# A change to a kernel

A Trainium2 kernel in raw Bass for eight cores. Each change is traced through the code before it is run; then its result is given, and at the end why.

## The inputs

From the reference program:

~~~python
kernel_name = 'mk_prb_d1_jaxref_1024_a6f9cf'
def setup_inputs(seed: int = 0):
    np.random.seed(seed)
    _w = jnp.asarray
    def _L0_attn_setup():
        import jax, jax.numpy as jnp
        import numpy as np
        D_MODEL = 1024
        N_HEADS = 16
        HEAD_DIM = D_MODEL // N_HEADS
        B, N = (4, 4096)
        EPS = 1e-06
        def _feature_map(x):
            return jnp.where(x > 0, x + 1.0, jnp.exp(x))
        key = jax.random.key(seed)
        ks = jax.random.split(key, 9)
        s = 1.0 / np.sqrt(D_MODEL)
        return {'x': jax.random.normal(ks[0], (B, N, D_MODEL), jnp.float32), 'Wq': jax.random.normal(ks[1], (D_MODEL, D_MODEL), jnp.float32) * s, 'bq': jax.random.normal(ks[2], (D_MODEL,), jnp.float32) * 0.02, 'Wk': jax.random.normal(ks[3], (D_MODEL, D_MODEL), jnp.float32) * s, 'bk': jax.random.normal(ks[4], (D_MODEL,), jnp.float32) * 0.02, 'Wv': jax.random.normal(ks[5], (D_MODEL, D_MODEL), jnp.float32) * s, 'bv': jax.random.normal(ks[6], (D_MODEL,), jnp.float32) * 0.02, 'Wo': jax.random.normal(ks[7], (D_MODEL, D_MODEL), jnp.float32) * s, 'bo': jax.random.normal(ks[8], (D_MODEL,), jnp.float32) * 0.02}
    _L0_attn_in = _L0_attn_setup()
    def _L0_ffn_setup():
        import jax, jax.numpy as jnp
        import numpy as np
        DIM = 1024
        DEPTH = 7
        PAR = 8
        N_NODES = 2 ** (DEPTH + 1) - 1
        WIDTH = PAR * N_NODES
        key = jax.random.key(seed)
        k1, k2, k3, k4 = jax.random.split(key, 4)
        init_k = float(np.sqrt(1.0 / DIM))
        init_k2 = float(np.sqrt(1.0 / ((DEPTH + 1) * PAR)))
        oldx = jax.random.normal(k1, (4, 2048, DIM), dtype=jnp.float32)
        W_in = jax.random.uniform(k2, (WIDTH, DIM), jnp.float32, -init_k, init_k)
        b_in = jax.random.uniform(k3, (WIDTH,), jnp.float32, -init_k, init_k)
        W_out = jax.random.uniform(k4, (DIM, WIDTH), jnp.float32, -init_k2, init_k2)
        return {'oldx': oldx, 'W_in': W_in, 'b_in': b_in, 'W_out': W_out}
    _L0_ffn_in = _L0_ffn_setup()
    _d = {
        "L0_attn_x": _L0_attn_in["x"],
        "L0_attn_Wq": _L0_attn_in["Wq"],
        "L0_attn_bq": _L0_attn_in["bq"],
        "L0_attn_Wk": _L0_attn_in["Wk"],
        "L0_attn_bk": _L0_attn_in["bk"],
        "L0_attn_Wv": _L0_attn_in["Wv"],
        "L0_attn_bv": _L0_attn_in["bv"],
        "L0_attn_Wo": _L0_attn_in["Wo"],
        "L0_attn_bo": _L0_attn_in["bo"],
        "L0_ffn_W_in": _L0_ffn_in["W_in"],
        "L0_ffn_b_in": _L0_ffn_in["b_in"],
        "L0_ffn_W_out": _L0_ffn_in["W_out"],
    }
    _x0 = _d["L0_attn_x"]
    _d["L0_attn_x"] = jax.random.normal(jax.random.fold_in(jax.random.key(seed), 1), (16, 2048, 1024), dtype=_x0.dtype)
    del _x0
    return _d
~~~

## The kernel

This version passes the check below.

~~~python
import numpy as np
import ml_dtypes
import concourse.bass as bass
import concourse.mybir as mybir
from concourse.bass_utils import run_bass_kernel_spmd
F32 = mybir.dt.float32
BF16 = mybir.dt.bfloat16
AF = mybir.ActivationFunctionType
ALU = mybir.AluOpType
NCORES = 8
D = 1024
SEQ = 2048
TPB = 16
NB = 2
NT = TPB * NB
NG = 4
GROUPS = NB * NG
NH = 16
PAR = 8
NNODES = 255
NF = 4
TD = 6
EPS_LN = 1e-5
EPS_AT = 1e-6
SET_LN = "natural_log_exp_and_others"
SET_SILU = "silu_and_others"
def _chunk_col(tree, node):
    if node < 15:
        return 0, 15 * tree + node
    bits = []
    while node > 30:
        bits.append(node % 2 == 0)
        node = (node - 1) // 2
    chunk = 1
    for right in reversed(bits):
        chunk = 2 * chunk + int(right)
    return chunk, 16 * tree + node - 15
def _path_tables():
    path = np.zeros((128, 256), dtype=np.float32)
    thr = np.full((128, 2), -0.5, dtype=np.float32)
    for tree in range(PAR):
        for node in range(31):
            chunk, col = _chunk_col(tree, node)
            n = node
            rights = 0
            while n > 0:
                up = (n - 1) // 2
                right = n == 2 * up + 2
                path[_chunk_col(tree, up)[1], 128 * chunk + col] = 1.0 if right else -1.0
                rights += int(right)
                n = up
            thr[col, chunk] = rights - 0.5
    return path, thr
def ring_table():
    order = []
    take = order.append
    for g in range(GROUPS):
        for pr in range(4):
            if g == 1 and pr == 2:
                take(("bd", g, 0))
            take(("q", g, pr))
        for p in range(PAR):
            take(("l", g, p))
            if g == NG:
                take(("m", g, p))
        for i in range(4):
            take(("o", g, i))
    return {key: ((2 + k) % 3, order[k - 3] if k >= 3 else None) for k, key in enumerate(order)}
def build_nc():
    nc = bass.Bass("TRN2", target_bir_lowering=False)
    def din(name, shape):
        return nc.dram_tensor(name, shape, F32, kind="ExternalInput").ap()
    x_d = din("x", [NT * 128, D])
    y_d = nc.dram_tensor("y", [NT * 128, D], F32, kind="ExternalOutput").ap()
    wq_d = din("wqt", [D, D])
    wk_d = din("wkt", [D, D])
    wv_d = din("wvt", [D, D])
    wo_d = din("wot", [D, D])
    win_d = din("wint", [D, 2048])
    wout_d = din("woutt", [2048, D])
    bk_d = din("bk", [1, D])
    bv_d = din("bv", [2, 512])
    bcol_d = din("bcol", [128, 24])
    nrm_d = nc.dram_tensor("nrm", [128, 512], F32, kind="Internal").ap()
    path_np, thr_np = _path_tables()
    ident_d = nc.inline_tensor(np.eye(128, dtype=ml_dtypes.bfloat16), name="identc").ap()
    path_d = nc.inline_tensor(path_np.astype(ml_dtypes.bfloat16), name="pathc").ap()
    thr_d = nc.inline_tensor(thr_np, name="thrc").ap()
    def sb(name, cols, dt):
        return nc.alloc_sbuf_tensor(name, [128, cols], dt).ap()
    s_kvw = sb("s_kvw", 16384, BF16)
    s_wq = sb("s_wq", 8192, BF16)
    s_wo = sb("s_wo", 8192, BF16)
    s_win = sb("s_win", 16384, BF16)
    s_xnt = [sb(f"s_xnt{g}", 4096, BF16) for g in range(GROUPS)]
    s_x = [sb(f"s_x{i}", D, F32) for i in range(3)]
    s_phi = sb("s_phi", 4096, BF16)
    s_msk = sb("s_msk", 8192, BF16)
    s_xn = [sb(f"s_xn{i}", D, BF16) for i in range(2)]
    s_ident = sb("s_ident", 128, BF16)
    s_path = sb("s_path", 256, BF16)
    s_kb = [sb(f"s_kb{b}", 64, BF16) for b in range(NB)]
    s_rn3 = sb("s_rn3", 1024, F32)
    s_bv = sb("s_bv", 512, F32)
    s_thr = sb("s_thr", 2, F32)
    s_bcol = sb("s_bcol", 24, F32)
    s_bq1 = sb("s_bq1", 8, F32)
    s_nb = sb("s_nb", 16, F32)
    s_cns = sb("s_cns", 3, F32)
    s_st = [sb(f"s_st{i}", 12, F32) for i in range(2)]
    s_mv = [sb(f"s_mv{i}", 2, F32) for i in range(2)]
    s_rs = [sb(f"s_rs{i}", 2, F32) for i in range(2)]
    s_wk = s_kvw[:, 0:8192]
    s_wv = s_kvw[:, 8192:16384]
    s_wout = s_kvw
    s_bk1 = s_phi[:, 0:2048].bitcast(F32)
    s_e = s_phi[:, 2048:3072]
    s_phik = [s_msk[:, 0:1024], s_msk[:, 1024:2048]]
    s_v = [s_msk[:, 2048:3104], s_msk[:, 3104:4160]]
    s_kf = s_msk[:, 4160:6208].bitcast(F32)
    s_kvs = s_msk[:, 7152:8192].bitcast(F32)
    kvs3 = s_kvs.rearrange("p (j m) -> p j m", j=8)
    f_x = [s_wq[:, 2048 * i:2048 * (i + 1)].bitcast(F32) for i in range(NF)]
    f_kf = [s_win[:, 2048 * i:2048 * (i + 1)].bitcast(F32) for i in range(NF)]
    f_phik = [s_win[:, 8192 + 1024 * i:8192 + 1024 * (i + 1)] for i in range(NF)]
    f_xn = [s_win[:, 12288 + 1024 * i:12288 + 1024 * (i + 1)] for i in range(NF)]
    f_v = [s_wo[:, 1056 * i:1056 * (i + 1)] for i in range(NF)]
    f_e = [s_wo[:, 4224 + 1024 * i:4224 + 1024 * (i + 1)] for i in range(2)]
    s_bd = [s_phi[:, 3072:4096], s_xn[0]]
    s_tmp = [s_rn3[:, 0:512], s_msk[:, 5120:6144].bitcast(F32)]
    s_dec = s_msk[:, 1536:2048]
    s_sil = [s_xn[1], s_bv.bitcast(BF16)]
    SCALED = (2, 0, 1, 3)
    s_nrm = s_rn3[:, 0:512]
    def rn_of(g, pr):
        if g == 0:
            k = SCALED.index(pr)
            return s_kvw[:, 8192 + 2048 * k:8192 + 2048 * (k + 1)].bitcast(F32)
        if pr < 2:
            return s_xnt[g - 1][:, 2048 * pr:2048 * (pr + 1)].bitcast(F32)
        return s_msk[:, 6144:8192].bitcast(F32) if pr == 2 else s_rn3
    pp = [nc.alloc_psum_tensor(f"p{i}", [128, 1024], F32).ap() for i in range(4)]
    ppb = [p.bitcast(BF16) for p in pp]
    def bank(i):
        return pp[i // 2][:, 512 * (i % 2):512 * (i % 2 + 1)]
    def bank_b(i):
        return ppb[i // 2][:, 1024 * (i % 2):1024 * (i % 2 + 1)]
    def heads(buf):
        return buf.rearrange("p (h j) -> p h j", h=NH)
    def x_of(t):
        return f_x[t] if t < NF else s_x[(t - NF) % 3]
    def xn_of(t):
        return f_xn[t] if t < NF else s_xn[t % 2]
    def kf_of(t):
        return f_kf[t] if t < NF else s_kf
    def e_of(t):
        return f_e[t % 2] if t < NF else s_e
    def phik_of(t):
        return f_phik[t] if t < NF else s_phik[t % 2]
    def v_of(t):
        return f_v[t] if t < NF else s_v[t % 2]
    def xnt3(t):
        return s_xnt[t // 4].rearrange("p (c j) -> p c j", c=8)[
            :, :, 128 * (t % 4):128 * (t % 4 + 1)]
    ring = ring_table()
    def sem(name):
        return nc.semaphore(name).__enter__()
    d_xf = [sem(f"d_xf{t}") for t in range(NF)]
    d_x = [sem(f"d_x{i}") for i in range(3)]
    d_y = [sem(f"d_y{i}") for i in range(3)]
    d_xt = [sem(f"d_xt{i}") for i in range(2)]
    d_ident, d_bk, d_bv, d_cst = sem("d_ident"), sem("d_bk"), sem("d_bv"), sem("d_cst")
    d_wk = [sem(f"d_wk{c}") for c in range(8)]
    d_wv = [sem(f"d_wv{c}") for c in range(8)]
    d_wo, d_wq, d_win = sem("d_wo"), sem("d_wq"), sem("d_win")
    d_wout = [sem(f"d_wout{i}") for i in range(5)]
    d_nrm = sem("d_nrm")
    d_rn = [sem(f"d_rn{pr}") for pr in range(4)]
    v_cns, v_st, v_mv, v_xn = sem("v_cns"), sem("v_st"), sem("v_mv"), sem("v_xn")
    v_kf, v_phik, v_bk1, v_bq1 = sem("v_kf"), sem("v_phik"), sem("v_bk1"), sem("v_bq1")
    v_kb, v_tmp, v_bd, v_bdt = sem("v_kb"), sem("v_tmp"), sem("v_bd"), sem("v_bdt")
    a_ln, a_rs, a_xt, a_e = sem("a_ln"), sem("a_rs"), sem("a_xt"), sem("a_e")
    a_v, a_kvs, a_m = sem("a_v"), sem("a_kvs"), sem("a_m")
    t_xt, t_k, t_v, t_kv = sem("t_xt"), sem("t_k"), sem("t_v"), sem("t_kv")
    t_bdt, t_m = sem("t_bdt"), sem("t_m")
    g_zero = sem("g_zero")
    t_q, t_n, t_l, t_c, t_oa, t_o = (sem(n) for n in ("t_q", "t_n", "t_l", "t_c", "t_oa", "t_o"))
    a_q, a_nl, a_rn, a_silu = sem("a_q"), sem("a_nl"), sem("a_rn"), sem("a_silu")
    v_qmin, v_phi, v_qn, v_dec = sem("v_qmin"), sem("v_phi"), sem("v_qn"), sem("v_dec")
    v_on, v_rt, v_lf, v_msk, v_y = (sem(n) for n in ("v_on", "v_rt", "v_lf", "v_msk", "v_y"))
    v_nb = sem("v_nb")
    def loads_x(s):
        return 16 * ((s - NF) // 3 + 1)
    def buf_x(s):
        return (s - NF) % 3
    def stores_y(s):
        return 16 * (1 + sum(1 for r in range(NT, s) if buf_x(r) == buf_x(s)))
    def chunk_of(c):
        return s_msk[:, 512 * c:512 * (c + 1)]
    LOADS_WO = 16 * 8
    def xt_ready(eng, t):
        if t < TD:
            eng.wait_ge(a_xt, t + 1)
        else:
            eng.wait_ge(d_xt[t % 2], 16 * ((t - TD) // 2 + 1))
    def prog_sync():
        Y = nc.sync
        for t in range(NF):
            Y.dma_start(out=f_x[t], in_=x_d[128 * t:128 * (t + 1), :]).then_inc(d_xf[t], 16)
        def load_x(s):
            t = s % NT
            Y.dma_start(out=s_x[buf_x(s)], in_=x_d[128 * t:128 * (t + 1), :]).then_inc(
                d_x[buf_x(s)], 16)
        Y.wait_ge(d_wk[3], 16)
        Y.dma_start(out=s_bk1, in_=bass.AP(tensor=bk_d.tensor, offset=bk_d.offset,
                                           ap=[[0, 128], [1, D]])).then_inc(d_bk, 16)
        Y.wait_ge(d_wk[7], 16)
        load_x(NF)
        Y.wait_ge(d_wv[3], 16)
        load_x(NF + 1)
        Y.wait_ge(d_wv[6], 16)
        load_x(NF + 2)
        Y.dma_start(out=s_path, in_=path_d).then_inc(d_cst, 16)
        Y.dma_start(out=s_thr, in_=thr_d).then_inc(d_cst, 16)
        Y.dma_start(out=s_bcol, in_=bcol_d).then_inc(d_cst, 16)
        for a in range(2):
            Y.dma_start(out=s_bv[64 * a:64 * a + 64, :],
                        in_=bass.AP(tensor=bv_d.tensor, offset=bv_d.offset + 512 * a,
                                    ap=[[0, 64], [1, 512]])).then_inc(d_bv, 16)
        for t in range(NF, NT):
            Y.wait_ge(v_xn, t + 1)
            if t >= TD:
                Y.dma_start_transpose(out=xnt3(t), in_=s_xn[t % 2]).then_inc(d_xt[t % 2], 16)
            load_x(t + 3)
        def spread_n(g):
            Y.wait_ge(a_rn, g + 1)
            Y.dma_start(out=nrm_d, in_=s_nrm).then_inc(d_nrm, 16)
            Y.wait_ge(d_nrm, 16 * (g + 1))
            for pr in SCALED:
                for a in range(2):
                    row = 64 * (pr % 2) + 2 * (pr // 2) + a
                    Y.dma_start(
                        out=rn_of(g, pr)[64 * a:64 * a + 64, :].rearrange("p (h j) -> p h j", h=2),
                        in_=bass.AP(tensor=nrm_d.tensor, offset=nrm_d.offset + 512 * row,
                                    ap=[[0, 64], [32 * 512, 2], [1, 512]])).then_inc(d_rn[pr], 16)
        for t in range(NT - 1):
            if t % 4 == 0:
                spread_n(t // 4)
            Y.wait_ge(v_y, t + 1)
            Y.dma_start(out=y_d[128 * t:128 * (t + 1), :], in_=s_x[buf_x(NT + t)]).then_inc(
                d_y[buf_x(NT + t)], 16)
            if t + 3 < NT:
                Y.wait_ge(d_y[buf_x(NT + t)], stores_y(NT + t))
                load_x(NT + t + 3)
        t = NT - 1
        for half in range(2):
            c = slice(512 * half, 512 * (half + 1))
            Y.wait_ge(v_y, NT + half)
            Y.dma_start(out=y_d[128 * t:128 * (t + 1), c],
                        in_=s_x[buf_x(NT + t)][:, c]).then_inc(d_y[buf_x(NT + t)], 16)
        for s in range(2 * NT - 3, 2 * NT):
            Y.wait_ge(d_y[buf_x(s)], stores_y(s) + (16 if s == 2 * NT - 1 else 0))
    def prog_pool():
        G = nc.gpsimd
        G.wait_ge(d_xf[0], 16)
        for s_w, w_d, ds in ((s_wk, wk_d, d_wk), (s_wv, wv_d, d_wv)):
            for c in range(8):
                G.dma_start(out=s_w[:, 1024 * c:1024 * (c + 1)],
                            in_=w_d[128 * c:128 * (c + 1), :]).then_inc(ds[c], 16)
        def load_chunk(s_w, w_d, d_w, c, cols):
            G.dma_start(out=s_w[:, cols * c:cols * (c + 1)],
                        in_=w_d[128 * c:128 * (c + 1), :]).then_inc(d_w, 16)
        def load_w(s_w, w_d, d_w, n):
            G.dma_start(out=s_w.rearrange("p (c j) -> p c j", c=n),
                        in_=w_d.rearrange("(c p) j -> p c j", p=128)).then_inc(d_w, 16)
        G.wait_ge(t_kv, NF)
        G.memset(s_kb[0], 0.0)
        G.memset(s_bd[0], 0.0).then_inc(g_zero, 1)
        n = 0
        for t in range(TD, TD + 24):
            G.wait_ge(d_xt[t % 2], 16 * ((t - TD) // 2 + 1))
            while 3 * n < 4 * (t - TD + 1):
                c = n % 8
                if n < 8:
                    load_chunk(s_wo, wo_d, d_wo, c, 1024)
                elif n < 16:
                    load_chunk(s_wq, wq_d, d_wq, c, 1024)
                else:
                    h = 1024 * (n // 8 - 2)
                    G.dma_start(out=s_win[:, 2048 * c + h:2048 * c + h + 1024],
                                in_=win_d[128 * c:128 * (c + 1), h:h + 1024]).then_inc(d_win, 16)
                n += 1
        G.wait_ge(t_v, NT)
        load_w(s_wout[:, 0:8192], wout_d[0:1024, :], d_wout[0], 8)
        G.wait_ge(v_bd, 1)
        G.wait_ge(d_xt[0], 16 * (NT - TD) // 2)
        G.memset(s_kb[1], 0.0)
        G.memset(s_bd[1], 0.0).then_inc(g_zero, 1)
        for k in range(4):
            G.wait_ge(v_qn, k + 1)
            load_w(s_wout[:, 8192 + 2048 * k:8192 + 2048 * (k + 1)],
                   wout_d[1024 + 256 * k:1024 + 256 * (k + 1), :], d_wout[1 + k], 2)
        G.wait_ge(t_oa, 4 * NG)
        for c in range(8):
            load_chunk(s_wo, wo_d, d_wo, c, 1024)
    def prog_act():
        S = nc.scalar
        S.dma_start(out=s_ident, in_=ident_d).then_inc(d_ident, 16)
        S.preload_act_table_set(SET_LN)
        S.wait_ge(v_cns, 1)
        def rstd(t):
            k = t % 2
            S.wait_ge(v_mv, t + 1)
            S.activation(s_rs[k][:, 0:1], s_mv[k][:, 1:2], AF.Ln,
                         bias=s_cns[:, 0:1]).then_inc(a_ln, 1)
            S.wait_ge(a_ln, t + 1)
            S.activation(s_rs[k][:, 1:2], s_rs[k][:, 0:1], AF.Exp, scale=-0.5).then_inc(a_rs, 1)
        def copy_xt(t, bk):
            S.wait_ge(t_xt, t + 1)
            S.copy(xnt3(t), bank_b(bk).rearrange("p (c j) -> p c j", c=8)).then_inc(a_xt, 1)
        def exp_k(t):
            S.wait_ge(v_kf, t + 1)
            done = t - 1 if t < NF else t
            if done > 0:
                S.wait_ge(v_phik, done)
            S.activation(e_of(t), kf_of(t), AF.Exp, bias=s_cns[:, 2:3]).then_inc(a_e, 1)
        def copy_v(t, slot):
            S.wait_ge(t_v, t + 1)
            if t >= NF + 2:
                S.wait_ge(t_kv, t - 1)
            S.copy(heads(v_of(t))[:, :, 0:64],
                   pp[slot].rearrange("p (h j) -> p h j", h=NH)).then_inc(a_v, 1)
        def save_kv(b):
            S.wait_ge(t_kv, TPB * (b + 1))
            if b > 0:
                S.wait_ge(v_bd, b)
            src = pp[3].rearrange("p (b r) -> p b r", b=2)[:, :, 0:264].rearrange(
                "p b (j m) -> p b j m", j=4)[:, :, :, 0:65]
            S.copy(s_kvs.rearrange("p (b j m) -> p b j m", b=2, j=4), src).then_inc(a_kvs, 1)
        def copy_m(n, j, half, bk):
            S.wait_ge(t_m, n + 1)
            S.copy(s_wo[:, 1024 * j + 512 * half:1024 * j + 512 * (half + 1)],
                   bank(bk)).then_inc(a_m, 1)
        for t in range(NF):
            rstd(t)
            if t > 0:
                copy_xt(t - 1, 2 * (t - 1))
        copy_xt(NF - 1, 2 * (NF - 1))
        for t in range(NF):
            exp_k(t)
        rstd(NF)
        for t in range(NF):
            copy_v(t, t)
            if t == 2:
                copy_xt(NF, 0)
        rstd(NF + 1)
        for t in range(NF, NT):
            if t == TPB:
                save_kv(0)
            if t + 1 < TD:
                copy_xt(t + 1, 4)
            exp_k(t)
            r = t - TPB - 4
            if 0 <= r < 8:
                copy_m(2 * r, r, 0, 5)
            if t + 2 < NT:
                rstd(t + 2)
            copy_v(t, 1)
            if 0 <= r < 8:
                copy_m(2 * r + 1, r, 1, 5)
        def exp_q(g, pr):
            slot = ring["q", g, pr][0]
            for h in range(2):
                j = 2 * pr + h
                S.wait_ge(t_q, 8 * g + j + 1)
                if g == 0 and j == 0:
                    S.wait_ge(v_phik, NT)
                S.activation(s_phi[:, 512 * j:512 * (j + 1)], pp[slot][:, 512 * h:512 * (h + 1)],
                             AF.Exp, bias=s_bcol[:, j:j + 1]).then_inc(a_q, 1)
        def recip_n(g):
            S.wait_ge(t_n, g + 1)
            S.activation(s_nrm, bank(6), AF.Ln, bias=s_cns[:, 1:2]).then_inc(a_nl, 1)
            S.wait_ge(a_nl, g + 1)
            S.activation(s_nrm, s_nrm, AF.Exp, scale=-1.0).then_inc(a_rn, 1)
        def silu(g, p):
            slot = ring["l", g, p][0]
            k = 8 * g + p
            if k >= 2:
                S.wait_ge(v_msk, k - 1)
            for ab in range(2):
                c = 2 * p + ab
                if c == 0:
                    S.wait_ge(v_dec, g + 1)
                else:
                    S.wait_ge(t_l, 16 * g + c + 1)
                S.activation(s_sil[p % 2][:, 512 * ab:512 * (ab + 1)],
                             pp[slot][:, 512 * ab:512 * (ab + 1)], AF.Silu,
                             bias=s_bcol[:, 8 + c:9 + c]).then_inc(a_silu, 1)
        for g in range(GROUPS):
            exp_q(g, 0)
            if g == 0:
                save_kv(1)
            for pr in range(1, 4):
                exp_q(g, pr)
            recip_n(g)
            S.preload_act_table_set(SET_SILU)
            for p in range(PAR):
                if g == 0 and p == 0:
                    S.wait_ge(d_xt[1], 16 * (NT - TD) // 2)
                if g == 0 and p == 1:
                    S.wait_ge(v_bd, 2)
                silu(g, p)
                if g == NG:
                    slot = ring["m", g, p][0]
                    for half in range(2):
                        S.wait_ge(t_m, 16 + 2 * p + half + 1)
                        S.copy(s_wo[:, 1024 * p + 512 * half:1024 * p + 512 * (half + 1)],
                               bank(2 * slot + half)).then_inc(a_m, 1)
            if g < GROUPS - 1:
                S.preload_act_table_set(SET_LN)
    def prog_vec():
        V = nc.vector
        V.memset(s_cns[:, 0:1], EPS_LN)
        V.memset(s_cns[:, 1:2], 1e-18)
        V.memset(s_cns[:, 2:3], -1.0)
        for buf in f_v + s_v[:1]:
            V.memset(heads(buf)[:, :, 64:65], 1.0)
        V.memset(heads(s_v[1])[:, :, 64:65], 1.0).then_inc(v_cns, 1)
        def ln_stats(t):
            k, x = t % 2, x_of(t)
            if t < NF:
                V.wait_ge(d_xf[t], 16)
            else:
                V.wait_ge(d_x[buf_x(t)], loads_x(t))
            V.bn_stats(s_st[k][:, 0:6], x[:, 0:512])
            V.bn_stats(s_st[k][:, 6:12], x[:, 512:1024]).then_inc(v_st, 1)
            V.wait_ge(v_st, t + 1)
            if t >= 2:
                V.wait_ge(a_rs, t - 1)
            V.bn_aggr(s_mv[k], s_st[k]).then_inc(v_mv, 1)
        def ln_apply(t):
            k = t % 2
            V.wait_ge(a_rs, t + 1)
            if NF + 2 <= t < TD + 2:
                V.wait_ge(t_xt, t - 1)
            elif t >= TD + 2:
                V.wait_ge(d_xt[k], 16 * ((t - TD) // 2))
            V.tensor_scalar(xn_of(t), x_of(t), s_mv[k][:, 0:1], s_rs[k][:, 1:2],
                            ALU.subtract, ALU.mult).then_inc(v_xn, 1)
        def add_bk(t, slot):
            V.wait_ge(t_k, t + 1)
            if t > NF:
                V.wait_ge(v_phik, t)
            V.tensor_tensor(kf_of(t), pp[slot], s_bk1, ALU.add).then_inc(v_kf, 1)
        def max_k(t):
            V.wait_ge(a_e, t + 1)
            if t >= NF + 2:
                V.wait_ge(t_kv, t - 1)
            V.scalar_tensor_tensor(phik_of(t), e_of(t), 1.0, kf_of(t),
                                   ALU.min, ALU.max).then_inc(v_phik, 1)
        def build_kb(b):
            kb3 = s_kb[b].rearrange("p (j f) -> p j f", f=4)
            V.wait_ge(a_kvs, b + 1)
            V.wait_ge(g_zero, b + 1)
            for a in range(2):
                p = slice(64 * a, 64 * a + 64)
                V.tensor_copy(kb3[p, 0:4, a:a + 1], kvs3[p, 0:4, 64:65])
                i = V.tensor_copy(kb3[p, 4:8, 2 + a:3 + a], kvs3[p, 4:8, 64:65])
            i.then_inc(v_kb, 1)
        def build_bd(b):
            bd3 = s_bd[b].rearrange("p (j f) -> p j f", j=8)
            tmp = s_tmp[b].rearrange("p (j m) -> p j m", j=8)
            V.tensor_tensor(tmp, s_bv.rearrange("p (j m) -> p j m", j=8),
                            kvs3[:, :, 64:65].broadcast_to([128, 8, 64]),
                            ALU.mult).then_inc(v_tmp, 1)
            V.wait_ge(v_tmp, b + 1)
            V.tensor_tensor(bd3[0:64, :, 0:64], tmp[0:64], kvs3[0:64, :, 0:64], ALU.add)
            V.tensor_tensor(bd3[64:128, :, 64:128], tmp[64:128], kvs3[64:128, :, 0:64],
                            ALU.add).then_inc(v_bd, 1)
        for t in range(NF):
            ln_stats(t)
            ln_apply(t)
        V.wait_ge(d_bk, 16)
        V.tensor_scalar(s_bk1, s_bk1, 1.0, None, ALU.add).then_inc(v_bk1, 1)
        V.wait_ge(v_bk1, 1)
        for t in range(NF):
            add_bk(t, t)
        for t in range(NF):
            max_k(t)
        for t in (NF, NF + 1):
            ln_stats(t)
            ln_apply(t)
        for t in range(NF, NT):
            add_bk(t, 0)
            if t + 2 < NT:
                ln_stats(t + 2)
            max_k(t)
            if t + 2 < NT:
                ln_apply(t + 2)
            if t == TPB:
                V.wait_ge(d_cst, 48)
                V.tensor_scalar(s_bq1, s_bcol[:, 0:8], 1.0, None, ALU.add).then_inc(v_bq1, 1)
                V.tensor_scalar(s_nb, s_bcol[:, 8:24], -1.0, None, ALU.mult).then_inc(v_nb, 1)
                V.wait_ge(v_nb, 1)
            if t == TPB + 1:
                build_kb(0)
            if t == TPB + 2:
                V.wait_ge(d_bv, 32)
                build_bd(0)
            if t == TPB + 3:
                V.wait_ge(t_bdt, 1)
                V.tensor_copy(s_bd[0], bank_b(5)).then_inc(v_bdt, 1)
        def phi_q(g, pr):
            slot = ring["q", g, pr][0]
            for h in range(2):
                j = 2 * pr + h
                k = 8 * g + j + 1
                pt, ph = pp[slot][:, 512 * h:512 * (h + 1)], s_phi[:, 512 * j:512 * (j + 1)]
                V.wait_ge(a_q, k)
                V.tensor_scalar(ph, ph, 1.0, None, ALU.min).then_inc(v_qmin, 1)
                V.wait_ge(v_qmin, k)
                V.scalar_tensor_tensor(ph, pt, s_bq1[:, j:j + 1], ph, ALU.add,
                                       ALU.max).then_inc(v_phi, 1)
        def scale_phi(g, pr):
            rn, ph = rn_of(g, pr), s_phi[:, 1024 * pr:1024 * (pr + 1)]
            V.wait_ge(d_rn[pr], 32 * (g + 1))
            V.scalar_tensor_tensor(ph, rn, 1.0 / EPS_AT, ph, ALU.min,
                                   ALU.mult).then_inc(v_qn, 1)
        def dec(g):
            slot = ring["l", g, 0][0]
            V.wait_ge(t_l, 16 * g + 1)
            V.tensor_scalar(s_dec, pp[slot][:, 0:512], s_bcol[:, 8:9],
                            0.0, ALU.add, ALU.is_gt).then_inc(v_dec, 1)
        def top(g, c):
            V.wait_ge(t_c, 2 * g + 2 - c)
            V.tensor_scalar(chunk_of(c), pp[3][:, 512 * c:512 * (c + 1)], s_thr[:, c:c + 1], None,
                            ALU.is_ge).then_inc(v_on, 1)
        def right(g, c):
            slot = ring["l", g, c // 2][0]
            V.wait_ge(a_silu, 16 * g + c + 1)
            if c == 1:
                V.wait_ge(v_on, 2 * g + 1)
                V.wait_ge(t_c, 2 * g + 2)
            elif c % 2 == 0:
                V.wait_ge(v_lf, 7 * g + c // 2)
                if c == 6 and g > 0:
                    V.wait_ge(v_qn, 4 * g + 1)
            V.scalar_tensor_tensor(chunk_of(2 * c + 1), pp[slot][:, 512 * (c % 2):512 * (c % 2 + 1)],
                                   s_nb[:, c:c + 1], chunk_of(c), ALU.is_gt,
                                   ALU.mult).then_inc(v_rt, 1)
        def left(g, c):
            V.wait_ge(v_rt, 7 * g + c)
            V.tensor_tensor(chunk_of(2 * c), chunk_of(c), chunk_of(2 * c + 1),
                            ALU.subtract).then_inc(v_lf, 1)
        def mask(g, p):
            k = 8 * g + p
            V.wait_ge(a_silu, 16 * g + 2 * p + 2)
            if p == 0:
                V.wait_ge(v_on, 2 * g + 2)
            V.wait_ge(v_lf, 7 * g + min(2 * p + 1, 7))
            if p == 0:
                m = s_msk[0:127, 0:512]
                V.tensor_tensor(m, m, s_sil[0][0:127, 0:512], ALU.mult)
                m = s_msk[:, 512:1024]
                V.tensor_tensor(m, m, s_sil[0][:, 512:1024], ALU.mult).then_inc(v_msk, 1)
            else:
                m = s_msk[:, 1024 * p:1024 * (p + 1)]
                V.tensor_tensor(m, m, s_sil[p % 2], ALU.mult).then_inc(v_msk, 1)
        def add_y(t, slot):
            s = NT + t
            V.wait_ge(t_o, t + 1)
            V.wait_ge(d_x[buf_x(s)], loads_x(s))
            V.tensor_tensor(s_x[buf_x(s)], pp[slot], s_x[buf_x(s)], ALU.add).then_inc(v_y, 1)
        for g in range(GROUPS):
            phi_q(g, 0)
            phi_q(g, 1)
            if g == 1:
                slot = ring["bd", g, 0][0]
                V.wait_ge(t_bdt, 2)
                V.tensor_copy(s_bd[1], bank_b(2 * slot)).then_inc(v_bdt, 1)
            phi_q(g, 2)
            phi_q(g, 3)
            dec(g)
            if g == 0:
                build_kb(1)
                build_bd(1)
            top(g, 1)
            right(g, 1)
            left(g, 1)
            top(g, 0)
            mask(g, 0)
            for p in range(1, 4):
                if p == 3:
                    scale_phi(g, 2)
                    if g == 0:
                        scale_phi(g, 0)
                for c in (2 * p, 2 * p + 1):
                    right(g, c)
                if g == 0 and p == 3:
                    scale_phi(g, 1)
                    scale_phi(g, 3)
                for c in (2 * p, 2 * p + 1):
                    left(g, c)
                mask(g, p)
            for p, pr in ((4, 0), (5, 1), (6, 3)):
                if g > 0:
                    scale_phi(g, pr)
                mask(g, p)
            mask(g, 7)
            for i_ in range(4):
                t = 4 * g + i_
                slot = ring["o", g, i_][0]
                if t < NT - 1:
                    add_y(t, slot)
            if g == GROUPS - 1:
                x = s_x[buf_x(2 * NT - 1)]
                V.wait_ge(d_x[buf_x(2 * NT - 1)], loads_x(2 * NT - 1))
                for half in range(2):
                    c = slice(512 * half, 512 * (half + 1))
                    V.wait_ge(t_o, NT + half)
                    V.tensor_tensor(x[:, c], pp[slot][:, c], x[:, c], ALU.add).then_inc(v_y, 1)
    def prog_pe():
        T = nc.tensor
        def transpose_xn(t, bk):
            T.wait_ge(v_xn, t + 1)
            pb, xn = bank_b(bk), xn_of(t)
            for c in range(8):
                i = T.transpose(pb[:, 128 * c:128 * (c + 1)], xn[:, 128 * c:128 * (c + 1)],
                                s_ident)
            i.then_inc(t_xt, 1)
        def proj(t, slot, s_w, chunks):
            g, q = t // 4, t % 4
            for c in chunks:
                for half in range(2):
                    i = T.matmul(pp[slot][:, 512 * half:512 * (half + 1)],
                                 s_xnt[g][:, 512 * c + 128 * q:512 * c + 128 * (q + 1)],
                                 s_w[:, 1024 * c + 512 * half:1024 * c + 512 * (half + 1)],
                                 start=(c == 0), stop=(c == 7))
            return i
        def kv(t):
            first, last = t % TPB == 0, t % TPB == TPB - 1
            phik, v = phik_of(t), heads(v_of(t))
            T.wait_ge(v_phik, t + 1)
            T.wait_ge(a_v, t + 1)
            if t == 0:
                T.wait_ge(a_v, NF)
            if t == TPB:
                T.wait_ge(a_kvs, 1)
            for h in range(NH):
                a, j = h % 2, h // 2
                c0 = 512 * (j // 4) + 66 * (j % 4)
                i = T.matmul(pp[3][64 * a:64 * a + 64, c0:c0 + 65], phik[:, 64 * h:64 * h + 64],
                             v[:, h, 0:65], start=(first and j % 4 == 0),
                             stop=(last and j % 4 == 3), tile_position=(0, 64 * a))
            i.then_inc(t_kv, 1)
        def transpose_bd(b, bk):
            T.wait_ge(v_bd, b + 1)
            pb = bank_b(bk)
            for j in range(8):
                i = T.transpose(pb[:, 128 * j:128 * (j + 1)], s_bd[b][:, 128 * j:128 * (j + 1)],
                                s_ident)
            i.then_inc(t_bdt, 1)
        def make_m(b, j, half, bk):
            T.matmul(bank(bk), s_bd[b][:, 128 * j:128 * (j + 1)],
                     s_wo[:, 1024 * j + 512 * half:1024 * j + 512 * (half + 1)],
                     start=True, stop=True).then_inc(t_m, 1)
        def first(s_w, d_w, c, tiles):
            T.wait_ge(d_w[c], 16)
            for t in tiles:
                i = proj(t, t, s_w, (c,))
            return i
        def warm(n):
            for _ in range(n):
                T.transpose(bank_b(7)[:, 0:128], s_ident, s_ident)
        T.wait_ge(d_ident, 16)
        warm(36)
        transpose_xn(0, 0)
        warm(8)
        T.wait_ge(a_xt, 1)
        first(s_wk, d_wk, 0, (0,))
        transpose_xn(1, 2)
        first(s_wk, d_wk, 1, (0,))
        T.wait_ge(a_xt, 2)
        for c in (0, 1):
            first(s_wk, d_wk, c, (1,))
        transpose_xn(2, 4)
        first(s_wk, d_wk, 2, (0, 1))
        T.wait_ge(a_xt, 3)
        for c in (0, 1, 2):
            first(s_wk, d_wk, c, (2,))
        transpose_xn(3, 6)
        first(s_wk, d_wk, 3, (0, 1, 2))
        T.wait_ge(a_xt, 4)
        for c in range(4):
            first(s_wk, d_wk, c, (3,))
        for c in range(4, 7):
            first(s_wk, d_wk, c, range(NF))
        for t in range(NF):
            first(s_wk, d_wk, 7, (t,)).then_inc(t_k, 1)
        for t in (0, 1):
            T.wait_ge(v_kf, t + 1)
            for c in (0, 1):
                first(s_wv, d_wv, c, (t,))
        first(s_wv, d_wv, 2, (0, 1))
        T.wait_ge(v_kf, 3)
        for c in (0, 1, 2):
            first(s_wv, d_wv, c, (2,))
        first(s_wv, d_wv, 3, (0, 1, 2))
        T.wait_ge(v_kf, 4)
        for c in range(4):
            first(s_wv, d_wv, c, (3,))
        for c in (4, 5):
            first(s_wv, d_wv, c, range(NF))
        for t in range(NF):
            first(s_wv, d_wv, 6, (t,))
            first(s_wv, d_wv, 7, (t,)).then_inc(t_v, 1)
            if t == 2:
                T.wait_ge(a_v, 1)
                transpose_xn(NF, 0)
        for t in range(NF, NT):
            xt_ready(T, t)
            if t > NF:
                T.wait_ge(v_kf, t)
            proj(t, 0, s_wk, range(8)).then_inc(t_k, 1)
            for r in (range(NF) if t == NF else [t - 1]):
                kv(r)
            if t + 1 < TD:
                T.wait_ge(a_v, NF)
                if t > NF:
                    T.wait_ge(a_xt, t + 1)
                transpose_xn(t + 1, 4)
            r = t - TPB - 4
            if 0 <= r < 8:
                if r == 0:
                    T.wait_ge(v_bdt, 1)
                    T.wait_ge(d_wo, LOADS_WO)
                else:
                    T.wait_ge(a_m, 2 * r)
                make_m(0, r, 0, 5)
            T.wait_ge(a_v, t)
            proj(t, 1, s_wv, range(8)).then_inc(t_v, 1)
            if 0 <= r < 8:
                T.wait_ge(a_m, 2 * r + 1)
                make_m(0, r, 1, 5)
            if t == TPB + 3:
                T.wait_ge(a_v, NF)
                transpose_bd(0, 5)
        def slot_free(key):
            slot, before = ring[key]
            if before is None:
                T.wait_ge((v_kf, a_v, a_m)[slot], (NT, NT, 16)[slot])
                return slot
            kind, g, n = before
            if kind == "q":
                T.wait_ge(v_phi, 8 * g + 2 * n + 2)
            elif kind == "l":
                if n < 4:
                    T.wait_ge(v_rt, 7 * g + 2 * n + 1)
                else:
                    T.wait_ge(a_silu, 16 * g + 2 * n + 2)
            elif kind == "m":
                T.wait_ge(a_m, 16 + 2 * n + 2)
            elif kind == "bd":
                T.wait_ge(v_bdt, 2)
            else:
                T.wait_ge(v_y, 4 * g + n + 1)
            return slot
        def q_pair(g, pr):
            slot = slot_free(("q", g, pr))
            for h in range(2):
                j = 2 * pr + h
                for c in range(8):
                    i = T.matmul(pp[slot][:, 512 * h:512 * (h + 1)],
                                 s_wq[:, 1024 * c + 128 * j:1024 * c + 128 * (j + 1)],
                                 s_xnt[g][:, 512 * c:512 * (c + 1)],
                                 start=(c == 0), stop=(c == 7))
                i.then_inc(t_q, 1)
        def norm(g):
            b = g // NG
            if g > 0:
                T.wait_ge(v_on, 2 * g)
            else:
                T.wait_ge(a_kvs, 2)
            if g % NG == 0:
                T.wait_ge(v_kb, b + 1)
            T.wait_ge(v_phi, 8 * g + 8)
            for j in range(8):
                q = j % 4
                i = T.matmul(pp[3][32 * q:32 * q + 32, 0:512], s_kb[b][:, 4 * j:4 * j + 32],
                             s_phi[:, 512 * j:512 * (j + 1)], start=(j < 4), stop=(j >= 4),
                             tile_position=(0, 32 * q))
            i.then_inc(t_n, 1)
        def logits(g, p):
            slot = slot_free(("l", g, p))
            for ab in range(2):
                c0 = 256 * p + 128 * ab
                for c in range(8):
                    i = T.matmul(pp[slot][:, 512 * ab:512 * (ab + 1)],
                                 s_win[:, 2048 * c + c0:2048 * c + c0 + 128],
                                 s_xnt[g][:, 512 * c:512 * (c + 1)],
                                 start=(c == 0), stop=(c == 7))
                i.then_inc(t_l, 1)
        def counts(g):
            T.wait_ge(a_nl, g + 1)
            T.wait_ge(v_dec, g + 1)
            for c in (1, 0):
                T.matmul(pp[3][:, 512 * c:512 * (c + 1)], s_path[:, 128 * c:128 * (c + 1)], s_dec,
                         start=True, stop=True).then_inc(t_c, 1)
        def out_attn(g, i_, slot, halves):
            for j in range(8):
                if i_ == 0:
                    if j % 2 == 0:
                        T.wait_ge(v_qn, 4 * g + SCALED.index(j // 2) + 1)
                    if g % NG == 0:
                        T.wait_ge(a_m, 16 * (g // NG) + 2 * j + 2)
                for half in halves:
                    i = T.matmul(pp[slot][:, 512 * half:512 * (half + 1)],
                                 s_phi[:, 512 * j + 128 * i_:512 * j + 128 * (i_ + 1)],
                                 s_wo[:, 1024 * j + 512 * half:1024 * j + 512 * (half + 1)],
                                 start=(j == 0), stop=False)
            return i
        def out_ffn(g, i_, slot, halves):
            for n in range(16):
                if g == 0 and i_ == 0 and n >= 8 and n % 2 == 0:
                    T.wait_ge(d_wout[n // 2 - 3], 16)
                if i_ == 0 and n % 2 == 0:
                    T.wait_ge(v_msk, 8 * g + n // 2 + 1)
                for half in halves:
                    i = T.matmul(pp[slot][:, 512 * half:512 * (half + 1)],
                                 s_msk[:, 512 * n + 128 * i_:512 * n + 128 * (i_ + 1)],
                                 s_wout[:, 1024 * n + 512 * half:1024 * n + 512 * (half + 1)],
                                 start=False, stop=(n == 15))
            return i
        for g in range(GROUPS):
            b = g // NG
            if g == 0:
                T.wait_ge(d_wq, 16 * 8)
            if g == NG:
                xt_ready(T, NT - 1)
                xt_ready(T, NT - 2)
            q_pair(g, 0)
            if g == 0:
                kv(NT - 1)
            q_pair(g, 1)
            if g == 1:
                transpose_bd(1, 2 * slot_free(("bd", g, 0)))
            q_pair(g, 2)
            q_pair(g, 3)
            if g == 0:
                T.wait_ge(d_win, 16 * 16)
            logits(g, 0)
            norm(g)
            for p in range(PAR):
                if p > 0:
                    logits(g, p)
                if p == 1:
                    counts(g)
                if g == NG:
                    slot = slot_free(("m", g, p))
                    if p == 0:
                        T.wait_ge(v_bdt, 2)
                        T.wait_ge(d_wo, 2 * LOADS_WO)
                    for half in range(2):
                        make_m(1, p, half, 2 * slot + half)
            for i_ in range(4):
                slot = slot_free(("o", g, i_))
                if 4 * g + i_ < NT - 1:
                    out_attn(g, i_, slot, (0, 1)).then_inc(t_oa, 1)
                    if g == 0 and i_ == 0:
                        T.wait_ge(d_wout[0], 16)
                    out_ffn(g, i_, slot, (0, 1)).then_inc(t_o, 1)
                else:
                    for half in range(2):
                        out_attn(g, i_, slot, (half,))
                        out_ffn(g, i_, slot, (half,)).then_inc(t_o, 1)
    prog_sync()
    prog_pool()
    prog_act()
    prog_vec()
    prog_pe()
    return nc
def _prepare(inputs):
    f = {k: np.asarray(v, dtype=np.float32) for k, v in inputs.items()}
    x = f["L0_attn_x"]
    win, bin_, wout = f["L0_ffn_W_in"], f["L0_ffn_b_in"], f["L0_ffn_W_out"]
    wint = np.zeros((D, 16, 128), dtype=np.float32)
    woutt = np.zeros((16, 128, D), dtype=np.float32)
    bcol = np.zeros((128, 24), dtype=np.float32)
    bcol[:, 0:8] = f["L0_attn_bq"].reshape(8, 128).T
    for tree in range(PAR):
        for node in range(NNODES):
            chunk, col = _chunk_col(tree, node)
            row = tree * NNODES + node
            wint[:, chunk, col] = win[row]
            woutt[chunk, col] = wout[:, row]
            bcol[col, 8 + chunk] = bin_[row]
    woutt[0, 127] = f["L0_attn_bo"]
    shared = {
        "wqt": np.ascontiguousarray(f["L0_attn_Wq"].T),
        "wkt": np.ascontiguousarray(f["L0_attn_Wk"].T),
        "wvt": np.ascontiguousarray(f["L0_attn_Wv"].T),
        "wot": np.ascontiguousarray(f["L0_attn_Wo"].T),
        "wint": wint.reshape(D, 2048),
        "woutt": woutt.reshape(2048, D),
        "bk": f["L0_attn_bk"][None, :],
        "bv": np.ascontiguousarray(
            f["L0_attn_bv"].reshape(8, 2, 64).transpose(1, 0, 2)).reshape(2, 512),
        "bcol": bcol,
    }
    return [{"x": np.ascontiguousarray(x[NB * c:NB * c + NB].reshape(NT * 128, D)), **shared}
            for c in range(NCORES)]
def kernel(**inputs):
    in_maps = _prepare(inputs)
    nc = build_nc()
    res = run_bass_kernel_spmd(nc, in_maps, core_ids=list(range(NCORES)))
    outs = [np.asarray(r["y"]).reshape(2, SEQ, D) for r in res.results]
    return np.concatenate(outs, axis=0)
~~~

## The check

Each version is built for the chip and then run in the instruction-level simulator with its race detector on. The run must end, and the outputs must be finite and agree with the reference within bounds. A version can fail by a data race, a semaphore race, a deadlock, NaN or inf, wrong values, a read of memory that it has not written, or a refusal by the build. The simulator fills memory that was never written with NaN and refuses most reads of bytes that still belong to an earlier tile. The race detector takes semaphore waits and drains, with what follows from them, as order. Queue order serves between TensorE's matmuls and transposes, except in the row-tile case below; on another engine it does not order a compute instruction's write after an earlier compute instruction's read, whatever the distance. It also counts as data races, when nothing orders them, two engines on one PSUM bank and 32-partition quadrant, reads included; two matmuls from different row tiles of one tiling mode into one bank and quadrant; and two Pool instructions in which different Q7 cores both read or both write the same 16 partitions, the cores being counted from each operand's start partition. A wait on an engine's compute instruction covers its earlier compute instructions. Most reads of SBUF or PSUM bytes last written under another tensor's name are refused, padding included.

## Change 1, to the kernel above

~~~diff
--- before.py
+++ after.py
@@ -19,7 +19,7 @@
 PAR = 8
 NNODES = 255
 NF = 4
-TD = 6
+TD = 4
 EPS_LN = 1e-5
 EPS_AT = 1e-6
 SET_LN = "natural_log_exp_and_others"
@@ -351,14 +351,10 @@
         rstd(NF)
         for t in range(NF):
             copy_v(t, t)
-            if t == 2:
-                copy_xt(NF, 0)
         rstd(NF + 1)
         for t in range(NF, NT):
             if t == TPB:
                 save_kv(0)
-            if t + 1 < TD:
-                copy_xt(t + 1, 4)
             exp_k(t)
             r = t - TPB - 4
             if 0 <= r < 8:
@@ -441,9 +437,7 @@
         def ln_apply(t):
             k = t % 2
             V.wait_ge(a_rs, t + 1)
-            if NF + 2 <= t < TD + 2:
-                V.wait_ge(t_xt, t - 1)
-            elif t >= TD + 2:
+            if t >= TD + 2:
                 V.wait_ge(d_xt[k], 16 * ((t - TD) // 2))
             V.tensor_scalar(xn_of(t), x_of(t), s_mv[k][:, 0:1], s_rs[k][:, 1:2],
                             ALU.subtract, ALU.mult).then_inc(v_xn, 1)
@@ -714,9 +708,6 @@
         for t in range(NF):
             first(s_wv, d_wv, 6, (t,))
             first(s_wv, d_wv, 7, (t,)).then_inc(t_v, 1)
-            if t == 2:
-                T.wait_ge(a_v, 1)
-                transpose_xn(NF, 0)
         for t in range(NF, NT):
             xt_ready(T, t)
             if t > NF:
@@ -724,11 +715,6 @@
             proj(t, 0, s_wk, range(8)).then_inc(t_k, 1)
             for r in (range(NF) if t == NF else [t - 1]):
                 kv(r)
-            if t + 1 < TD:
-                T.wait_ge(a_v, NF)
-                if t > NF:
-                    T.wait_ge(a_xt, t + 1)
-                transpose_xn(t + 1, 4)
             r = t - TPB - 4
             if 0 <= r < 8:
                 if r == 0:
~~~

### Trace

1. The hunks in order.
 - `TD = 6` becomes `TD = 4`. It feeds `xt_ready`, the SP transpose test, the Pool loop range, the totals `16 * (NT - TD) // 2` and `ln_apply`.
 - ACT, first-tile loop: `copy_xt(NF, 0)` goes (bank 0 read, `s_xnt[1]` write, `a_xt` increment 5).
 - ACT, main loop: `copy_xt(t + 1, 4)` goes (bank 4, `a_xt` increment 6).
 - DVE `ln_apply`: the `t_xt` branch goes; the `d_xt` branch now starts at t = 6.
 - PE, end of the V projections: `T.wait_ge(a_v, 1)` and `transpose_xn(NF, 0)` go (bank 0, `t_xt`).
 - PE, main loop: the block with `a_v >= NF`, `a_xt >= t + 1` and `transpose_xn(t + 1, 4)` goes.

2. `TD` on SP. `if t >= TD` now holds for every t in 4..31, so tiles 4 and 5 are transposed by DMA from `s_xn[0]` and `s_xn[1]` into `xnt3(4)` and `xnt3(5)`, in `s_xnt[1]`. The shape, the 2-byte dtype and the issuing engine match tile 6. All transposes are issued from SP, one stream, so the Trainium skill's warning about two transposing streams is not met. Each waits on `v_xn >= t + 1`, so its source is written.

3. Are the counts on `d_xt` still consistent? Even tiles 4, 6, ..., 30 make 14 transposes, total 224; odd tiles 5..31 likewise. `16 * (NT - TD) // 2` = 16*28//2 = 224, which Pool (`d_xt[0]`) and ACT (`d_xt[1]`) wait for. `xt_ready` for t = 4 asks 16, for t = 18 asks 16*8 = 128, for t = 31 asks 16*14 = 224. All are reachable and exact.

4. Could two transposes fill one semaphore together? Tile 6 is issued after `v_xn >= 7`, and `ln_apply(6)` waits `d_xt[0] >= 16*((6-4)//2)` = 16, so tile 4's DMA has landed. Tile 18 follows 16*7 = 112, tile 31 follows 16*13 = 208. At most one DMA per semaphore is in flight; no semaphore race.

5. `ln_apply` reuse of `s_xn`. Tiles 4 and 5 are the first writers of the two buffers; `f_xn` served tiles 0..3. Tile 6 overwrites `s_xn[0]` only after the wait in step 4. The removed `t_xt` waits guarded PE reads of `s_xn`, and those reads are gone. Closed by `V.wait_ge(d_xt[k], 16 * ((t - TD) // 2))`.

6. Pool now loops over 4..27. With `3 * n < 4 * (t - TD + 1)`, the first trip issues n = 0 and 1, and the last has 4*24 = 96, ending at n = 32, as many chunks as the phases need. These DMAs overwrite `s_wo`, `s_wq` and `s_win`, which alias `f_v`, `f_e`, `f_x`, `f_kf`, `f_phik` and `f_xn`. Does the earlier start expose them? `G.wait_ge(t_kv, NF)` stands before the loop; `kv(0..3)` follow `v_phik` and `a_v`, and the tile 0..3 transposes precede them on PE. The aliases are finished with.

7. ACT after the removal. `rstd(NF)` runs, then `copy_v(0..3)`, then `rstd(NF + 1)`. The remaining `copy_xt` calls cover tiles 0..3, so `a_xt` ends at 4; PE asks at most `a_xt >= 4`, because `xt_ready` uses `a_xt` only for t < 4. No wait is left without its increment.

8. PE, the first removed block. The wait that went with it is `T.wait_ge(a_v, 1)`. Bank 0 belongs to `pp[0]`, which held tile 0's V projection. Its reader is `copy_v(0, 0)` on ACT: `S.copy(heads(v_of(t))..., pp[slot]...)`, after `t_v >= 1`, incrementing `a_v` to 1. The next PE writer of `pp[0]` is now `proj(t, 0, s_wk, range(8))` at t = 4. What holds it back?

9. The waits of PE before that matmul: `xt_ready(T, 4)`, which is `d_xt[0] >= 16`; `if t > NF: T.wait_ge(v_kf, t)` does not apply at t = 4. Earlier PE waits are `d_ident`, `a_xt <= 4`, `v_kf <= 4` and the `d_wk` and `d_wv` loads. None is on `a_v`; the first such wait now is inside `kv(0)`, after the projection.

10. Does `d_xt[0] >= 16` carry order after `copy_v(0)` indirectly? Backwards: the transpose of tile 4 needs `v_xn >= 5`, from `ln_apply(4)`; that needs `a_rs >= 5`, from `rstd(4)`. On ACT `rstd(NF)` is issued before the `copy_v` loop, so `a_rs = 5` covers only earlier ACT work, the exps of tiles 0..3 among it. DVE's own predecessors, `max_k(0..3)`, wait on `a_e <= 4`, also before `copy_v`. SP's earlier waits are DMA loads. No chain passes through `a_v`.

11. In the kernel before the change, `xt_ready(T, 4)` waited `a_xt >= 5`, incremented by `copy_xt(4, 0)` after `copy_v(0..2)` on ACT, and PE waited `a_v >= 1` itself. Both edges are gone. So ACT's read of `pp[0]` (banks 0 and 1, all quadrants) and PE's write with `start=(c == 0)` into the same banks are unordered. The Trainium skill's PSUM page says a TensorE write and a ScalarE read in one bank and quadrant at once collide, and asks for semaphore guarding by bank.

12. The second removed PE block. The lost `a_v >= NF` also protected bank 4 (`pp[2]`), but nothing writes `pp[2]` in its place until `make_m` and `transpose_bd` on bank 5 at t >= 19, after waits such as `a_v >= t`. `kv(0)` writes `pp[3]` only after `T.wait_ge(a_v, NF)`. V projection 4 in `pp[1]` follows `T.wait_ge(a_v, t)` = 4. From t = 5, `pp[0]` is rewritten after `v_kf >= t`, which covers `add_bk(t - 1)`. These close.

13. Could a deadlock come first? Tile 4's load, `ln_apply(4)`, its transpose, `proj(4)`, `t_k = 5` and `add_bk(4)` form a forward chain without a cycle. All waits can be met.

14. Weighing: one fault stands, the missing order between `copy_v(0, 0)` reading `pp[0]` and `proj(4, 0, ...)` writing it. Even if DMA latency usually lets the copy finish first, the detector judges by waits, not timing, and none of those listed orders the pair. The forecast is a data race in PSUM at the first trip of PE's main loop.

Verdict before the run: it fails with a data race (chance of passing: 4 in 100).

### Result

The version failed with a data race.

~~~text
PsumBankConflict: PSUM bank conflict (core 0): PE WRITE(p0) and the earlier Activation READ(p0) both use PSUM bank 0, partitions 0-31, and nothing orders them: the earlier instruction is Activation instruction #20 and engine PE is only synchronized with Activation instructions through #19.
Prior Instruction I-500 : ACT TensorCopy out=[dt.bfloat16@s_wo_set:[[8192, 128], [66, 16], [1, 64]]] in=[dt.float32@p0_set:[[1024, 128], [1, 1024]]]  update:S[a_v]++1
Current Instruction I-3054 :  PE Matmult out=[dt.float32@p0_set:[[1024, 128], [1, 512]]] in=[dt.bfloat16@s_kvw_set:[[16384, 128], [1, 512]], dt.bfloat16@s_xnt1_set:[[4096, 128], [1, 128]]] start_tensor_calc=True stop_tensor_calc=False tile_size=(128, 128) tile_position=(0, 0) 
~~~

## Trying a fix

Steps 8 to 11 already found this fault. The Activation READ(p0), I-500, is `copy_v(0, 0)`; the PE WRITE(p0), I-3054, reading `s_xnt1` and `s_kvw`, is `proj(4, 0, ...)`. PE reaches only Activation #19, short of copy #20, because `T.wait_ge(a_v, 1)` was removed.

~~~diff
--- before.py
+++ after.py
@@ -711,4 +711,6 @@
         for t in range(NF, NT):
             xt_ready(T, t)
+            if t == NF:
+                T.wait_ge(a_v, 1)
             if t > NF:
                 T.wait_ge(v_kf, t)
~~~

The wait on `a_v` puts both halves of `proj(4, 0, ...)` after the copy that reads `p0`. It cannot block: `copy_v(0, 0)` needs `t_v >= 1`, which PE signals earlier. The DMA transposes still replace the PE ones, and the `d_xt` counts and buffer reuse hold as in steps 3 to 6. DVE reuse of `s_mv` for tiles 6 and 7 stays ordered through `t_k`, `d_xt` and `v_xn`. A hidden second fault is the small remaining risk. Chance of passing: 93 in 100.

The patched version passed the check.

The pass confirms that the missing order on `p0` was the fault and that no second failure of the check lay behind it; the patched version was not run on a chip. The patch cures the race: `T.wait_ge(a_v, 1)` waits for exactly the copy in question. It gives up only the unsafe overlap of `proj(4, 0, ...)` with that copy; both DMA transposes stay.

## Why change 1 failed

The Trainium skill's PSUM page decides the case: TensorE and ScalarE on one bank and quadrant need a semaphore. Before the change the removed `a_v` wait gave that order, and so did `a_xt >= 5` from `copy_xt(NF, 0)`. The page says the chip does not arbitrate: a collision raises an error and corrupts reads. A run on a chip can go wrong if the two overlap; how often was not measured.

The trace in hindsight. Steps 8 to 11 decided it: the removed `a_v` wait, the inventory of PE waits, and the `d_xt` chain that ends at `rstd(4)`.

Step 9 is false in its list: "Earlier PE waits are `d_ident`, `a_xt <= 4`, `v_kf <= 4` and the `d_wk` and `d_wv` loads." `transpose_xn(0..3)` also waits for `v_xn >= 1` to 4. Those reach back to `a_rs <= 4`, before the copies, so the finding stands.

The other counts recompute: 14 transposes and 224 per `d_xt` semaphore, Pool ending at n = 32. The pass of the patched version settles for the check that steps 2 to 7, 12 and 13 hid no further failure.

To carry over. When a change replaces a PE transpose and its ACT copy by a DMA transpose, list the waits that go with the removed block and check whether one of them also freed a PSUM bank for the next matmul there.
